# Moving the low-part split of the first-layer expert weights from the vector engine to GPSIMD, with a new schedule of pieces per step

A Trainium2 kernel in raw Bass, reviewed for correctness before it was run.

## The reference

~~~python
import numpy as np
import jax
import jax.numpy as jnp
def _softmax(x, axis=-1):
    return jax.nn.softmax(x, axis=axis)
def _gelu(x):
    return jax.nn.gelu(x, approximate=True)
def _silu(x):
    return jax.nn.silu(x)
def _sigmoid(x):
    return jax.nn.sigmoid(x)
def _layernorm(x, axis=-1, eps=1e-05):
    m = jnp.mean(x, axis=axis, keepdims=True)
    v = jnp.var(x, axis=axis, keepdims=True)
    return (x - m) / jnp.sqrt(v + eps)
def _scatter_add(tgt, idx, src, axis=0):
    return tgt.at[idx].add(src)
def _segment_sum(src, seg, n):
    return jax.ops.segment_sum(src, seg, n)
kernel_name = 'mk_adj_ffn_d1_adj_r2_cf4da2'
def setup_inputs(seed: int=0):
    np.random.seed(seed)
    _w = jnp.asarray
    def _rec_inputs():
        import jax
        import jax.numpy as jnp
        _gk = jax.random.key(seed)
        x = -0.000929 + 1 * jax.random.normal(jax.random.fold_in(_gk, 1), (64, 128, 128), jnp.float32)
        _w = (1.0 + jnp.arange(128, dtype=jnp.float32)) ** (-0.5)
        _w = _w / _w.mean()
        _pij = jnp.clip(0.125 * _w[:, None] * _w[None, :], 0.0, 1.0)
        _a = jax.random.uniform(jax.random.fold_in(_gk, 2), (64, 128, 128)) < _pij
        _a = jnp.logical_or(_a, jnp.eye(128, dtype=bool))
        _af = _a.astype(jnp.float32)
        adj = _af
        return (x, adj)
    x, adj = _rec_inputs()
    def _L0_gnn_setup():
        import jax, jax.numpy as jnp
        import numpy as np
        B, N = (1, 2048)
        D_IN, D_OUT, H = (128, 128, 8)
        HD = D_OUT // H
        NEG = -9000000000000000.0
        def _xavier(key, shape):
            lim = np.sqrt(6.0 / (shape[0] + shape[1])).astype(np.float32)
            return jax.random.uniform(key, shape, jnp.float32, -lim, lim)
        key = jax.random.key(seed)
        ks = jax.random.split(key, 8)
        x = jax.random.normal(ks[0], (B, N, D_IN), jnp.float32)
        adj = (jax.random.uniform(ks[1], (B, N, N)) < 0.05).astype(jnp.float32)
        idx = jnp.arange(N)
        adj = adj.at[:, idx, idx].set(1.0)
        Wq = _xavier(ks[2], (D_IN, D_OUT))
        bq = jnp.zeros((D_OUT,), jnp.float32)
        Wk = _xavier(ks[3], (D_IN, D_OUT))
        bk = jnp.zeros((D_OUT,), jnp.float32)
        Wv = _xavier(ks[4], (D_IN, D_OUT))
        bv = jnp.zeros((D_OUT,), jnp.float32)
        Wo = _xavier(ks[5], (D_OUT, D_OUT))
        bo = jnp.zeros((D_OUT,), jnp.float32)
        return dict(x=x, adj=adj, Wq=Wq, bq=bq, Wk=Wk, bk=bk, Wv=Wv, bv=bv, Wo=Wo, bo=bo)
    _L0_gnn_all = _L0_gnn_setup()
    _L0_gnn_in = {k: v for k, v in _L0_gnn_all.items() if k in ('Wq', 'bq', 'Wk', 'bk', 'Wv', 'bv', 'Wo', 'bo')}
    del _L0_gnn_all
    def _L0_ffn_setup():
        import jax, jax.numpy as jnp
        import numpy as np
        D_MODEL = 128
        N_EXPERTS = 16
        HIDDEN = 256
        SCALE = 0.02
        key = jax.random.key(seed)
        ks = jax.random.split(key, 5)
        x = jax.random.normal(ks[0], (4, 4096, D_MODEL), dtype=jnp.float32)
        gate_w = jax.random.normal(ks[1], (D_MODEL, N_EXPERTS), dtype=jnp.float32) * SCALE
        gate_b = jnp.zeros((N_EXPERTS,), dtype=jnp.float32)
        w1 = jax.random.normal(ks[2], (N_EXPERTS, D_MODEL, HIDDEN), dtype=jnp.float32) * SCALE
        w2 = jax.random.normal(ks[3], (N_EXPERTS, D_MODEL, HIDDEN), dtype=jnp.float32) * SCALE
        w3 = jax.random.normal(ks[4], (N_EXPERTS, HIDDEN, D_MODEL), dtype=jnp.float32) * SCALE
        return {'x': x, 'gate_w': gate_w, 'gate_b': gate_b, 'w1': w1, 'w2': w2, 'w3': w3}
    _L0_ffn_all = _L0_ffn_setup()
    _L0_ffn_in = {k: v for k, v in _L0_ffn_all.items() if k in ('gate_w', 'gate_b', 'w1', 'w2', 'w3')}
    del _L0_ffn_all
    return {'x': x, 'adj': adj, 'L0_gnn_Wq': _L0_gnn_in['Wq'], 'L0_gnn_bq': _L0_gnn_in['bq'], 'L0_gnn_Wk': _L0_gnn_in['Wk'], 'L0_gnn_bk': _L0_gnn_in['bk'], 'L0_gnn_Wv': _L0_gnn_in['Wv'], 'L0_gnn_bv': _L0_gnn_in['bv'], 'L0_gnn_Wo': _L0_gnn_in['Wo'], 'L0_gnn_bo': _L0_gnn_in['bo'], 'L0_ffn_gate_w': _L0_ffn_in['gate_w'], 'L0_ffn_gate_b': _L0_ffn_in['gate_b'], 'L0_ffn_w1': _L0_ffn_in['w1'], 'L0_ffn_w2': _L0_ffn_in['w2'], 'L0_ffn_w3': _L0_ffn_in['w3']}
def reference(x, adj, L0_gnn_Wq, L0_gnn_bq, L0_gnn_Wk, L0_gnn_bk, L0_gnn_Wv, L0_gnn_bv, L0_gnn_Wo, L0_gnn_bo, L0_ffn_gate_w, L0_ffn_gate_b, L0_ffn_w1, L0_ffn_w2, L0_ffn_w3):
    import jax
    import jax.numpy as jnp
    def _L0_gnn_ref(x, adj, Wq, bq, Wk, bk, Wv, bv, Wo, bo):
        import jax, jax.numpy as jnp
        import numpy as np
        B, N = (1, 2048)
        D_IN, D_OUT, H = (128, 128, 8)
        HD = D_OUT // H
        NEG = -9000000000000000.0
        def _xavier(key, shape):
            lim = np.sqrt(6.0 / (shape[0] + shape[1])).astype(np.float32)
            return jax.random.uniform(key, shape, jnp.float32, -lim, lim)
        b, n, _ = x.shape
        def split_heads(t):
            return t.reshape(b, n, H, HD).transpose(0, 2, 1, 3)
        q = split_heads(x @ Wq + bq)
        k = split_heads(x @ Wk + bk)
        v = split_heads(x @ Wv + bv)
        scores = jnp.einsum('bhqd,bhkd->bhqk', q, k) / np.float32(np.sqrt(HD))
        scores = jnp.where(adj[:, None, :, :] > 0, scores, jnp.float32(NEG))
        attn = jax.nn.softmax(scores, axis=-1)
        out = jnp.einsum('bhqk,bhkd->bhqd', attn, v)
        out = out.transpose(0, 2, 1, 3).reshape(b, n, D_OUT)
        return out @ Wo + bo
    def _L0_ffn_ref(x, gate_w, gate_b, w1, w2, w3):
        import jax, jax.numpy as jnp
        import numpy as np
        D_MODEL = 128
        N_EXPERTS = 16
        HIDDEN = 256
        SCALE = 0.02
        n_experts = w1.shape[0]
        logits = jnp.einsum('bsd,de->bse', x, gate_w) + gate_b
        probs = jax.nn.softmax(logits, axis=-1)
        top_probs, top_idx = jax.lax.top_k(probs, 2)
        top_probs = top_probs / jnp.sum(top_probs, axis=-1, keepdims=True)
        dispatch = jnp.sum(jax.nn.one_hot(top_idx, n_experts, dtype=x.dtype) * top_probs[..., None], axis=-2)
        h1 = jnp.einsum('bsd,edh->bseh', x, w1)
        h2 = jnp.einsum('bsd,edh->bseh', x, w2)
        hidden = jax.nn.silu(h1) * h2
        expert_out = jnp.einsum('bseh,eho->bseo', hidden, w3)
        return jnp.einsum('bseo,bse->bso', expert_out, dispatch)
    x = x + _L0_gnn_ref(_layernorm(x, axis=-1), adj, L0_gnn_Wq, L0_gnn_bq, L0_gnn_Wk, L0_gnn_bk, L0_gnn_Wv, L0_gnn_bv, L0_gnn_Wo, L0_gnn_bo)
    x = x + _L0_ffn_ref(_layernorm(x, axis=-1), L0_ffn_gate_w, L0_ffn_gate_b, L0_ffn_w1, L0_ffn_w2, L0_ffn_w3)
    return x
_drawn_inputs = setup_inputs
def setup_inputs(seed=0):
    import zlib
    import numpy as np
    out = dict(_drawn_inputs(seed))
    spreads = {'L0_gnn_bq': (0.0, 0.295),
     'L0_gnn_bk': (0.0, 0.8),
     'L0_gnn_bv': (0.0, 0.1),
     'L0_gnn_bo': (0.0, 0.1),
     'L0_ffn_gate_b': (0.0, 0.8)}
    factors = {'L0_ffn_gate_w': 8.0, 'L0_ffn_w1': 8.0, 'L0_ffn_w2': 8.0, 'L0_ffn_w3': 8.0}
    for name, (base, spread) in spreads.items():
        noise = np.random.default_rng([zlib.crc32(name.encode()), seed]).standard_normal(out[name].shape)
        drawn = base * np.exp(spread * noise) if base else spread * noise
        out[name] = jnp.asarray(drawn.astype(out[name].dtype))
    for name, factor in factors.items():
        out[name] = (out[name] * factor).astype(out[name].dtype)
    return out
~~~

## The kernel before

This version passed the check below.

Parts that the change does not touch are left out, as marked.

~~~python
from contextlib import ExitStack
import concourse.bass as bass
from concourse import mybir
F32 = mybir.dt.float32
F32R = mybir.dt.float32r
BF16 = mybir.dt.bfloat16
I32 = mybir.dt.int32
U32 = mybir.dt.uint32
ALU = mybir.AluOpType
ACT = mybir.ActivationFunctionType
AX = mybir.AxisListType
P = 128
EPS = 1e-5
NEG = -9000000000000000.0
QUAD = 4
def static(v):
    return isinstance(v, int)
def wait(eng, sem, count):
    if not static(count) or count > 0:
        eng.wait_ge(sem, count)
def graph_attention_moe(nc, x, adj, wq, bq, wk, bk, wv, bv, wo, bo, gate_w, gate_b, w1, w2, w3, out):
    G, N, D = x.shape
    E, _, HID = w1.shape
    HEADS = 8
    HD = D // HEADS
    assert N == P and D == P and HID == 2 * P and HD == 16 and G % QUAD == 0
    QSCALE = float(HD) ** -0.5
    TOKENS = G * N
    TOPK = 2
    REGION = TOKENS + P
    ROW = D + 2
    NT_MAX = TOPK * TOKENS // P + E - 1
    RING = 16
    NT = -(-NT_MAX // RING) * RING
    FILL_ROW = E * REGION
    UP, DOWN = 2 * HID, 2 * D
    CHUNK = 4
    PAIRS = 8
    LAG = 4
    TILE_LOOP = RING + LAG
    NCHUNK = G // CHUNK
    X_START, X_FIRST = 4, 12
    STATS, APPLY, XT, QKV = 5, 4, 3, 2
    T_FIRST = -STATS
    T_LOOP = 18
    T_LOOP_END = T_LOOP + (G - STATS - T_LOOP) // QUAD * QUAD
    T_LAST = G - QUAD + 9
    assert T_LOOP_END > T_LOOP
    PIECE = E * UP // 64
    SPLIT_FIRST = X_FIRST - 2
    SPLIT_STEPS = T_LOOP_END - SPLIT_FIRST + (E * UP - (T_LOOP_END - SPLIT_FIRST) * PIECE) // (2 * PIECE)
    assert E * UP == G * N and UP == 2 * DOWN and SPLIT_FIRST < T_LOOP and SPLIT_FIRST + SPLIT_STEPS < T_LAST
    assert (T_LOOP_END - SPLIT_FIRST) % 2 == 0
    xs = nc.dram_tensor("slots", (E * REGION + P, ROW), F32, kind="Internal").ap()
    ys = nc.dram_tensor("expert_rows", (TOPK * TOKENS, D), F32, kind="Internal").ap()
    with ExitStack() as ctx:
        def sb(name, shape, dt=F32):
            return ctx.enter_context(nc.sbuf_tensor(name, shape, dt))
        def sem(name):
            return ctx.enter_context(nc.semaphore(name))
        bank = [ctx.enter_context(nc.psum_tensor(f"bank{i}", [P, 512], F32)) for i in range(8)]
        score_bank, pt_bank, misc_bank = bank[0:4], bank[4:6], bank[6:8]
        with ExitStack() as first_use:
            adj_all = first_use.enter_context(nc.sbuf_tensor("adj_all", [P, G * N], F32))
            w12_sb = first_use.enter_context(nc.sbuf_tensor("w12_sb", [P, E * UP], F32))
        w12_hi, w12_lo = sb("w12_hi", [P, E * UP], F32R), sb("w12_lo", [P, E * UP], F32R)
        w3_sb = sb("w3_sb", [P, E * DOWN])
        no_edge = sb("no_edge", [P, G * N], BF16)
        x_all = sb("x_all", [P, G * D])
        wq_sb, wk_sb, wv_sb, wo_sb = (sb(n, [P, D]) for n in ("wq_sb", "wk_sb", "wv_sb", "wo_sb"))
        gw_sb = sb("gw_sb", [P, E])
        bo_bc, bv_cols, gb_bc = sb("bo_bc", [P, D]), sb("bv_cols", [P, P]), sb("gb_bc", [P, E])
        bqkv = sb("bqkv", [P, 3])
        ident, neg_ident = sb("ident", [P, P]), sb("neg_ident", [P, P], BF16)
        before_bf, ones_bf = sb("before_bf", [P, P], BF16), sb("ones_bf", [P, P], BF16)
        head_of, parity = sb("head_of", [P, HEADS]), sb("parity", [P, 2])
        bk_parity, bq_scaled = sb("bk_parity", [P, 2]), sb("bq_scaled", [P, 1])
        neg_half = sb("neg_half", [P, 2])
        expert_iota, region_base = sb("expert_iota", [P, E]), sb("region_base", [P, E])
        stats, mean_var = sb("stats", [P, 2, 6]), sb("mean_var", [P, 2, 2, 2])
        var_eps, rstd = sb("var_eps", [P, 2, 2]), sb("rstd", [P, 2, 2])
        xn, xnT = sb("xn", [P, 2, D]), sb("xnT", [P, 2, P])
# ... lines 83 to 114 left out
        tile_out = probs[:, :, :, :].rearrange("p b h n -> p (b h) n")
        pair_rows = w12_sb[:, 0:PAIRS * CHUNK * TOPK * D].rearrange("p (r g d) -> p r g d", r=PAIRS, g=CHUNK)
        pair_sum = x2n_kept[:, 0:2 * CHUNK, :].rearrange("p (r g) d -> p r g d", r=2)
        s = {n: sem(n) for n in (
# ... lines 119 to 131 left out
            "passed_done", "table_psum", "table_f", "table_done", "regions_filled",
            "w12_hi_done", "w12_lo_done", "tile_T_psum", "tile_T_hi_done", "tile_T_lo_done", "gemm1_psum", "silu_done",
            "hidden_done", "hT_psum", "hT_done",
            "gemm2_psum", "tile_out_done", "pair_added", "sum_done", "out_stored", "apart",
# ... lines 136 to 139 left out
        pair_loaded = [sem(f"pair_loaded{u}") for u in range(PAIRS)]
        def wait_apart(eng, semaphore, count):
            if static(count) and count <= 0:
                return
            eng.wait_ge(semaphore, count)
            eng.sem_inc(s["apart"], 1)
        def cols(tensor, g, width=D):
            return tensor[:, g * width:(g + 1) * width] if static(g) else tensor[:, bass.ds(g * width, width)]
        def kept_at(g):
            return x2n_kept[:, g % 16, :] if static(g) else x2n_kept[:, bass.ds(g % 16, 1), :].squeeze(1)
        def live(g):
            return not static(g) or 0 <= g < G
        def upto(count, most=G):
            return min(count, most) if static(count) else count
        def run_steps(eng, step):
            for t in range(T_FIRST, T_LOOP):
                step(t, t % QUAD)
            with eng.Fori(T_LOOP, T_LOOP_END - QUAD + 1, QUAD) as t:
                for k in range(QUAD):
                    step(t + k, (T_LOOP + k) % QUAD)
            for t in range(T_LOOP_END, T_LAST + 1):
                step(t, t % QUAD)
        def run_tiles(eng, tile_step):
            first, last = -2, NT + 3
            start = TILE_LOOP
            end = start + (NT - 2 - start) // RING * RING
            for t in range(first, start):
                tile_step(t, t % RING)
            with eng.Fori(start, end - RING + 1, RING) as t:
                for k in range(RING):
                    tile_step(t + k, (start + k) % RING)
            for t in range(end, last):
                tile_step(t, t % RING)
        def piece_of(t):
            i = t - SPLIT_FIRST
            if not static(i):
                return bass.ds(i * PIECE, PIECE)
            late = max(t - T_LOOP_END, 0)
            first = (i + late) * PIECE
            return slice(first, first + (2 if t >= T_LOOP_END else 1) * PIECE) if 0 <= i < SPLIT_STEPS else None
        def scatters(t, k):
            if static(t) and t >= G:
                return {0: (8, (0,)), 1: (9, (1, 2, 3))}.get(k, (0, ()))
            offset, us = {2: (10, (0,)), 3: (11, (1,)), 0: (12, (2,)), 1: (13, (3,))}[k]
            if static(t) and t >= G - 2:
                us = (0, 1) if k == 2 else (2, 3)
            return offset, us
        def quad_of(t, offset):
            if static(t):
                q = (t - offset) // QUAD
                return q if 0 <= q < G // QUAD else None
            return t
        def place_of(t, offset):
            return int(quad_of(t, offset) == G // QUAD - 1) if static(t) else 0
        def quad_count(t, offset, each=1):
            if static(t):
                return each * ((t - offset) // QUAD + 1)
            return (t - (offset - QUAD)) * each // QUAD if each % QUAD else (t - (offset - QUAD)) * (each // QUAD)
        block = ctx.enter_context(nc.Block())
        @block.sync
        def _(sp):
            x_v = x.rearrange("g n d -> n g d")
            adj_v = adj.rearrange("g n m -> n g m")
            xa = x_all[:, :].rearrange("p (g d) -> p g d", d=D)
            aa = adj_all[:, :].rearrange("p (g d) -> p g d", d=N)
            sp.dma_start(xa[:, 0:X_START, :], x_v[:, 0:X_START, :]).then_inc(s["x_start_loaded"], 16)
            for dst, src in ((wq_sb, wq), (wk_sb, wk), (wv_sb, wv), (wo_sb, wo), (gw_sb, gate_w)):
                sp.dma_start(dst[:, :], src).then_inc(s["small_loaded"], 16)
            for j, src in ((0, bq), (1, bk), (2, bv)):
# ... lines 209 to 215 left out
            sp.dma_start(aa[:, X_FIRST:G, :], adj_v[:, X_FIRST:G, :]).then_inc(s["adj_rest_loaded"], 16)
            w12_v = w12_sb[:, :].rearrange("p (e n) -> p e n", e=E)
            sp.dma_start(w12_v[:, :, 0:HID], w1.rearrange("e d h -> d e h")).then_inc(s["experts_loaded"], 16)
            sp.dma_start(w12_v[:, :, HID:UP], w2.rearrange("e d h -> d e h")).then_inc(s["experts_loaded"], 16)
            w3_v = w3_sb[:, :].rearrange("p (e n) -> p e n", e=E)
            for c in range(2):
# ... lines 222 to 228 left out
            for e in range(E):
                first = sp.snap(behind[e], min_val=e * REGION, max_val=e * REGION + TOKENS)
                sp.dma_start(xs[bass.ds(first, P), :], fill[:, :]).then_inc(s["regions_filled"], 16)
            for u in range(QUAD):
                sp.wait_ge(scattered[u], 16 * TOPK * (G // QUAD))
            sp.wait_ge(s["regions_filled"], 16 * (E + 1))
            sp.wait_ge(s["table_done"], 2)
            def load_tile(t, u, first_lap):
                if not first_lap:
                    wait_apart(sp, tile_scattered[u], t - u)
                row = sp.value_load(row_at[0:1, bass.ds(t, 1)], min_val=0, max_val=FILL_ROW)
                sp.dma_start(tile_in[:, u, :], xs[bass.ds(row, P), :]).then_inc(tile_loaded[u], 16)
            for t in range(RING):
                load_tile(t, t, True)
# ... lines 243 to 258 left out
        def _(pool):
# ... lines 260 to 275 left out
            g_.iota(dest[:, :, :], [[TOPK * P, QUAD], [1, TOPK]], base=0, channel_multiplier=TOPK,
                    allow_small_or_imprecise_dtypes=True).then_inc(s["const_zeroed"], 1)
            pool.wait_ge(s["const_zeroed"], 1)
            g_.affine_select(out=ident[:, :], in_=ident[:, :], compare_op=ALU.not_equal, fill=1.0, base=0,
                             pattern=[[-1, P]], channel_multiplier=1)
# ... lines 281 to 284 left out
            g_.iota(fill[:, D + 1:D + 2].bitcast(I32), [[1, 1]], base=TOPK * TOKENS, channel_multiplier=1)
            g_.tensor_scalar(region_base[:, :], region_base[:, :], float(P), None, ALU.mult)
            g_.affine_select(out=head_of[:, :], in_=head_of[:, :], compare_op=ALU.is_ge, fill=0.0, base=0,
                             pattern=[[-HD, HEADS]], channel_multiplier=1).then_inc(s["const_zeroed"], 1)
            pool.wait_ge(s["const_zeroed"], 2)
            g_.affine_select(out=head_of[:, :], in_=head_of[:, :], compare_op=ALU.is_ge, fill=0.0, base=HD - 1,
                             pattern=[[HD, HEADS]], channel_multiplier=-1).then_inc(s["const_made"], 1)
            def fill_half(t, offset, h):
                q, half = quad_count(t, offset), slice(2 * h, 2 * h + 2)
                made = 2 * q - 1 + h if static(q) else (t - 8) // 2
                if h == 0:
                    pool.wait_ge(s["gates_done"], q)
                    pool.wait_ge(s["slot_done"], q)
                    wait_apart(pool, s["dest_done"], quad_count(t, offset + QUAD))
                for u in range(half.start, half.stop):
                    wait_apart(pool, scattered[u], quad_count(t, offset + QUAD, 16 * TOPK))
                at = place_of(t, offset)
                g_.tensor_copy(rows[:, half, :, D], gates[:, at, half, :])
                g_.tensor_copy(rows[:, half, :, D + 1].bitcast(I32), dest[:, half, :])
                g_.tensor_copy(slot_out[:, half, :], slot[:, at, half, :]).then_inc(s["rows_made"], 1)
                wait_apart(pool, s["rows_made"], made)
                if h == 1:
                    g_.tensor_scalar(dest[:, :, :], dest[:, :, :], float(QUAD * P * TOPK), None, ALU.add
                                     ).then_inc(s["dest_done"], 1)
            def scatter_rows(t, offset, u):
                g = t - offset + u if static(t) else t + (u - offset)
                wait_apart(pool, s["row_data"], g + 1)
                for c in range(TOPK):
                    g_.indirect_dma_start(
                        out=xs, out_offset=bass.IndirectOffsetOnAxis(ap=slot_out[:, u, c:c + 1], axis=0),
                        in_=rows[:, u, c, :], in_offset=None,
                        bounds_check=FILL_ROW - 1, oob_is_err=False).then_inc(scattered[u], 16)
            def step(t, k):
                if live(t + STATS) or live(t - 2):
                    b = (k + 1) % 2
                    if live(t + STATS):
                        wait_apart(pool, s["mv1_done"], t + STATS + 1)
                    if live(t - 2):
                        wait_apart(pool, s["mv2_done"], t - 1)
                    g_.tensor_scalar(var_eps[:, b, :], mean_var[:, b, :, 1], EPS, None, ALU.add
                                     ).then_inc(s["eps_done"], 1)
                    wait_apart(pool, s["eps_done"], t - T_FIRST + 1)
                    g_.tensor_tensor(rstd[:, b, :], var_eps[:, b, :], neg_half[:, :], ALU.pow
                                     ).then_inc(s["rstd_done"], 1)
                g = t + XT
                if live(g):
                    if static(t) and g == 0:
                        pool.wait_ge(s["bias_done"], 1)
                    pool.wait_ge(s["xn_done"], g + 1)
                    g_.tensor_tensor(cols(x_all, g), cols(x_all, g), bo_bc[:, :], ALU.add).then_inc(s["x_bo_done"], 1)
                offset, us = scatters(t, k)
                if quad_of(t, offset) is not None:
                    for u in us:
                        if u % 2 == 0:
                            fill_half(t, offset, u // 2)
                        scatter_rows(t, offset, u)
            run_steps(pool, step)
            def scatter_tile(t, u):
                wait_apart(pool, s["tile_out_done"], t + 1)
                g_.indirect_dma_start(
                    out=ys, out_offset=bass.IndirectOffsetOnAxis(ap=tile_in[:, u, D + 1:D + 2].bitcast(I32), axis=0),
                    in_=tile_out[:, u, :], in_offset=None,
                    bounds_check=TOPK * TOKENS - 1, oob_is_err=False).then_inc(tile_scattered[u], 16)
            with pool.Fori(0, NT - RING + 1, RING) as t:
                for u in range(RING):
                    scatter_tile(t + u, u)
        @block.vector
        def _(dve):
            v = nc.vector
            v.memset(q_pairs[:, :, :, :], 0.0)
            dve.wait_ge(s["const_made"], 1)
            v.tensor_reduce(parity[:, :], head_of[:, :].rearrange("p (j a) -> p a j", a=2), AX.X, ALU.add
                            ).then_inc(s["parity_done"], 1)
            v.tensor_scalar(neg_ident[:, :], ident[:, :], NEG, None, ALU.mult)
            v.tensor_copy(next_free[:, :], region_base[:, :])
            def mark_absent(first, last):
                v.tensor_scalar(no_edge[:, first * N:last * N], adj_all[:, first * N:last * N], 0.0, None, ALU.is_le
                                ).then_inc(s["mask_done"], 1)
            def route_top2(t, k):
                wait_apart(dve, s["logit_done"], t - 3)
                v.max(top_val[:, k, :], logits[:, k, :]).then_inc(s["top_val_done"], 1)
                wait_apart(dve, s["top_val_done"], t - 3)
                v.max_index(top_idx[:, k, :], top_val[:, k, :], logits[:, k, :]).then_inc(s["top_idx_done"], 1)
                if k == 3:
                    if quad_of(t, 11) is not None:
                        dve.wait_ge(s["gap_exp_done"], quad_count(t, 11))
                    v.tensor_tensor(gap[:, :], top_val[:, :, 1], top_val[:, :, 0], ALU.subtract
                                    ).then_inc(s["gap_done"], 1)
            def route_onehot(t):
# ... lines 374 to 389 left out
                v.tensor_tensor(place[:, :, :], rank[:, 0:QUAD, :],
                                next_free[:, :].unsqueeze(1).to_broadcast([P, QUAD, E]), ALU.add
                                ).then_inc(s["place_done"], 1)
                dve.wait_ge(s["place_done"], q)
                v.tensor_tensor(next_free[:, :], rank[:, QUAD, :], next_free[:, :], ALU.add).then_inc(s["free_done"], 1)
            def route_slots(t, offset):
                q = quad_count(t, offset)
                for c in range(TOPK):
                    hot = v.tensor_tensor(place_hot[:, :, c, :], onehot[:, :, c, :], place[:, :, :], ALU.mult)
                hot.then_inc(s["place_hot_done"], 1)
                dve.wait_ge(s["place_hot_done"], q)
                at = place_of(t, offset)
                if not at:
                    wait(dve, s["rows_made"], quad_count(t, offset + QUAD, 2))
                with nc.allow_low_precision(reason="whole numbers below 2^24, exact in float32 and int32"):
                    v.tensor_reduce(slot[:, at, :, :].rearrange("p u c -> p (u c)"),
                                    place_hot[:, :, :, :].rearrange("p u c e -> p (u c) e"), AX.X, ALU.add
                                    ).then_inc(s["slot_done"], 1)
            def route_gates(t, offset):
                q = quad_count(t, offset)
                at = place_of(t, offset)
                if not at:
                    wait(dve, s["rows_made"], quad_count(t, offset + QUAD, 2))
                dve.wait_ge(s["gap_exp_done"], q)
                v.tensor_scalar(gap_den[:, :], gap_exp[:, :], 1.0, None, ALU.add).then_inc(s["gap_den_done"], 1)
                dve.wait_ge(s["gap_den_done"], q)
                v.reciprocal(gates[:, at, :, 0], gap_den[:, :]).then_inc(s["gate1_done"], 1)
                dve.wait_ge(s["gate1_done"], q)
                v.tensor_tensor(gates[:, at, :, 1], gates[:, at, :, 0], gap_exp[:, :], ALU.mult).then_inc(s["gates_done"], 1)
            def split_lo(t):
                piece = piece_of(t)
                dve.wait_ge(s["w12_hi_done"], t - SPLIT_FIRST + 1)
                v.tensor_tensor(w12_lo[:, piece], w12_sb[:, piece], w12_hi[:, piece].bitcast(F32), ALU.subtract
                                ).then_inc(s["w12_lo_done"], 1)
            def step(t, k):
                m0, m1 = misc_bank[k % 2], misc_bank[(k + 1) % 2]
                if static(t) and t == -STATS:
                    dve.wait_ge(s["x_start_loaded"], 16)
                if static(t) and t == X_START - STATS:
                    dve.wait_ge(s["x_first_loaded"], 16)
                if static(t) and t == X_FIRST - STATS:
                    dve.wait_ge(s["x_rest_loaded"], 16)
                if static(t) and t == -XT:
                    dve.wait_ge(s["small_loaded"], 16 * 10)
                    dve.wait_ge(s["parity_done"], 1)
                    v.tensor_scalar(bk_parity[:, :], parity[:, :], bqkv[:, 1:2], None, ALU.mult)
                    v.tensor_copy(bv_cols[:, :], bqkv[:, 2:3].to_broadcast([P, P]))
                    v.tensor_scalar(bq_scaled[:, :], bqkv[:, 0:1], QSCALE, None, ALU.mult).then_inc(s["const_dve"], 1)
                if static(t) and t == -QKV:
                    dve.wait_ge(s["bias_psum"], 1)
                    v.tensor_tensor(bo_bc[:, :], bank[0][:, 0:D], bo_bc[:, :], ALU.add).then_inc(s["bias_done"], 1)
                if static(t) and t == X_FIRST - 2:
                    dve.wait_ge(s["adj_rest_loaded"], 16)
                    mark_absent(X_FIRST, G)
                def row_max(h):
                    dve.wait_ge(s["score_psum"], 2 * t + h + 1)
                    v.tensor_reduce(neg_max[:, k % 2, 4 * h:4 * h + 4],
                                    score_bank[2 * (k % 2) + h][:, :].rearrange("p (a n) -> p a n", a=4),
                                    AX.X, ALU.max, negate=True).then_inc(s["max_done"], 1)
                g = t - 1
                if live(g):
                    dve.wait_ge(s["pt_psum"], 2 * g + 1)
                    wait(dve, s["pv_psum"], 2 * (g - 1) + 1)
# ... lines 453 to 477 left out
                if live(g):
# ... lines 479 to 481 left out
                    v.tensor_scalar(xn[:, b, :], cols(x_all, g), mean_var[:, b, 0, 0:1], rstd[:, b, 0:1],
                                    ALU.subtract, ALU.mult).then_inc(s["xn_done"], 1)
                if live(t):
                    row_max(1)
                g = t - 4
                if live(g):
                    dve.wait_ge(s["logit_psum"], g + 1)
                    wait(dve, s["x2T_psum"], upto(t - 2))
                    v.tensor_tensor(logits[:, k, :], m1[:, P:P + E], gb_bc[:, :], ALU.add).then_inc(s["logit_done"], 1)
                g = t - 3
                if live(g):
                    dve.wait_ge(s["x2T_psum"], g + 1)
                    v.tensor_copy(x2T[:, :], m1[:, 0:P]).then_inc(s["x2T_done"], 1)
                g = t + 1
                if live(g):
                    b = (k + 1) % 2
                    dve.wait_ge(s["qkv_done"], g + 1)
                    for j in range(4):
                        rows32 = slice(32 * j, 32 * j + 32)
                        spread = v.tensor_copy(q_pairs[rows32, b, j, :], qT[rows32, b, :])
                    spread.then_inc(s["q_spread"], 1)
                if static(t) and t == -1:
                    dve.wait_ge(s["adj_first_loaded"], 16)
                    mark_absent(0, X_FIRST)
                if live(t - 4):
                    route_top2(t, k)
                if k == 3 and quad_of(t, 7) is not None:
                    route_onehot(t)
                if not (static(t) and t >= G):
                    if k == 1 and quad_of(t, 9) is not None:
                        route_gates(t, 9)
                    if k == 2 and quad_of(t, 10) is not None:
                        route_slots(t, 10)
                if piece_of(t - 1) is not None:
                    split_lo(t - 1)
                if live(t - 1):
                    dve.wait_ge(s["pv_psum"], 2 * t)
                if k == 0 and quad_of(t, 8) is not None:
                    route_places(t, m0)
                g = t - 1
                if live(g):
                    o_ps = m0[:, 0:HEADS * (HD + 1)].rearrange("p (h d) -> p h d", h=HEADS)
                    v.reciprocal(recip_sum[:, :], o_ps[:, :, HD]).then_inc(s["recip_done"], 1)
                    dve.wait_ge(s["recip_done"], g + 1)
                    wait(dve, s["oT_psum"], g)
                    v.tensor_tensor(o_norm[:, :].rearrange("p (h d) -> p h d", h=HEADS), o_ps[:, :, 0:HD],
                                    recip_sum[:, :].unsqueeze(2).to_broadcast([P, HEADS, HD]), ALU.mult
                                    ).then_inc(s["o_done"], 1)
                g = t - 2
                if live(g):
                    b = (k + 1) % 2
                    dve.wait_ge(s["rstd_done"], t - T_FIRST + 1)
                    wait(dve, s["x2T_psum"], g - 3)
                    wait(dve, s["x2n_kept"], g - 3)
                    v.tensor_scalar(x2n[:, (k + 2) % 4, :], cols(x_all, g), mean_var[:, b, 1, 0:1], rstd[:, b, 1:2],
                                    ALU.subtract, ALU.mult).then_inc(s["x2n_done"], 1)
                if static(t) and t >= G and k == 0 and quad_of(t, 8) is not None:
                    route_gates(t, 8)
                    route_slots(t, 8)
            run_steps(dve, step)
            dve.wait_ge(s["free_done"], G // QUAD)
            v.tensor_copy(next_free_i[:, :], next_free[:, :]).then_inc(s["free_i_done"], 1)
            v.tensor_tensor(counts[:, :], next_free[:, :], region_base[:, :], ALU.subtract).then_inc(s["counts_done"], 1)
            dve.wait_ge(s["counts_psum"], 1)
            v.tensor_scalar(ntiles_a[:, :], misc_bank[0][0:E, 0:1], float(P - 1), None, ALU.add).then_inc(s["nt_a"], 1)
            dve.wait_ge(s["nt_a"], 1)
            v.tensor_scalar(ntiles_i[:, :], ntiles_a[:, :], P.bit_length() - 1, None, ALU.arith_shift_right
                            ).then_inc(s["nt_i"], 1)
            dve.wait_ge(s["nt_i"], 1)
# ... lines 551 to 556 left out
            dve.wait_ge(s["upto_done"], 1)
            v.tensor_scalar(passed[:, :], tile_iota[:, :], tiles_upto[:, :], None, ALU.is_ge
                            ).then_inc(s["passed_done"], 1)
            dve.wait_ge(s["table_psum"], 1)
            v.tensor_scalar(expert_f[:, :], misc_bank[0][0:1, 0:NT], float(E - 1), None, ALU.min)
            v.tensor_tensor(row_f[:, :], misc_bank[1][0:1, 0:NT], tile_row0[:, :], ALU.add).then_inc(s["table_f"], 1)
            dve.wait_ge(s["table_f"], 1)
            v.tensor_scalar(w_at[:, :], expert_f[:, :], float(DOWN), None, ALU.mult).then_inc(s["table_done"], 1)
            v.tensor_scalar(row_at[:, :], row_f[:, :], float(FILL_ROW), None, ALU.min).then_inc(s["table_done"], 1)
            def tile_step(t, k):
                g = t + 1
                if not static(g) or 0 <= g < NT:
                    b = (k + 1) % 2
                    dve.wait_ge(s["tile_T_hi_done"], g + 1)
                    wait(dve, s["gemm1_psum"], g - 1)
                    v.tensor_tensor(tile_T_lo[:, b, :], bank[6 + b][:, 0:P], tile_T_hi[:, b, :].bitcast(F32),
                                    ALU.subtract).then_inc(s["tile_T_lo_done"], 1)
                if not static(t) or 0 <= t < NT:
                    b = k % 2
                    dve.wait_ge(s["silu_done"], t + 1)
# ... lines 577 to 579 left out
                g = t - 1
                if not static(g) or 0 <= g < NT:
                    b = (k + 1) % 2
                    dve.wait_ge(s["hT_psum"], g + 1)
# ... lines 584 to 594 left out
        def _(act):
            a = nc.scalar
            def step(t, k):
# ... lines 598 to 627 left out
                offset, us = scatters(t, k)
                if quad_of(t, offset) is not None:
                    for u in us:
                        g = t - offset + u if static(t) else t + (u - offset)
                        act.wait_ge(s["x2n_kept"], g + 1)
                        if not static(g) or g >= QUAD:
                            act.wait_ge(scattered[u], quad_count(t, offset + QUAD, 16 * TOPK))
                        a.copy(rows[:, u, :, 0:D], kept_at(g).unsqueeze(1).to_broadcast([P, TOPK, D])
                               ).then_inc(s["row_data"], 1)
                piece = piece_of(t)
                if piece is not None:
                    if static(t) and t == SPLIT_FIRST:
                        act.wait_ge(s["experts_loaded"], 16 * 4)
                        act.wait_ge(s["mask_done"], 2)
                    a.copy(w12_hi[:, piece], w12_sb[:, piece]).then_inc(s["w12_hi_done"], 1)
                if live(t):
                    exps(1)
                if k == 0 and quad_of(t, 8) is not None:
                    q = quad_count(t, 8)
                    act.wait_ge(s["gap_done"], q)
# ... lines 648 to 650 left out
                if live(g):
                    b = (k + QKV) % 2
                    if static(t) and g == 0:
                        act.wait_ge(s["const_dve"], 1)
                    act.wait_ge(s["qkv_psum"], g + 1)
# ... lines 656 to 664 left out
            def tile_step(t, k):
                g = t + 1
                if not static(g) or 0 <= g < NT:
                    b = (k + 1) % 2
                    act.wait_ge(s["tile_T_psum"], g + 1)
                    wait(act, s["gemm1_psum"], g - 1)
                    a.copy(tile_T_hi[:, b, :], bank[6 + b][:, 0:P]).then_inc(s["tile_T_hi_done"], 1)
                if not static(t) or 0 <= t < NT:
                    b = k % 2
                    act.wait_ge(s["gemm1_psum"], t + 1)
                    wait(act, s["hidden_done"], t - 1)
                    a.activation(silu[:, b, :], bank[b][:, 0:HID], ACT.Silu).then_inc(s["silu_done"], 1)
                g = t - 3
                if not static(g) or 0 <= g < NT:
                    u = (k - 3) % RING
                    act.wait_ge(s["gemm2_psum"], g + 1)
                    if not static(g) or g >= RING:
                        act.wait_ge(tile_scattered[u], g - u)
                    a.activation(tile_out[:, u, :], bank[4 + (k + 1) % 2][:, 0:D], ACT.Copy,
# ... lines 684 to 688 left out
        def _(pe):
            mm, tr = nc.tensor.matmul, nc.tensor.transpose
            def step(t, k):
# ... lines 692 to 702 left out
                def transpose_probs(h):
                    g = t - 1
                    pe.wait_ge(s["exp_done"], 2 * g + h + 1)
                    wait(pe, s["pt1_done" if h else "pt0_done"], g)
                    for i in range(4):
                        last = tr(pt_bank[h][:, i * P:(i + 1) * P], probs[:, (k + 1) % 2, 4 * h + i, :], ident[:, :])
                    last.then_inc(s["pt_psum"], 1)
                def weigh_values(h):
                    g = t - 1
                    pe.wait_ge(s["pt1_done" if h else "pt0_done"], g + 1)
                    for head in range(4 * h, 4 * h + 4):
                        last = mm(m0[:, head * (HD + 1):(head + 1) * (HD + 1)], probsT[:, head, :],
                                  v_aug[:, (k + 3) % 4, head, :], start=True, stop=True)
                    last.then_inc(s["pv_psum"], 1)
                if live(t):
                    pe.wait_ge(s["q_spread"], t + 1)
                    if static(t):
                        pe.wait_ge(s["mask_done"], 1 if t < X_FIRST else 2)
                        pe.wait_ge(s["bias_done"], 1)
                    absent_edges(0)
# ... lines 723 to 742 left out
                if live(g):
                    if static(t) and g == 0:
                        pe.wait_ge(s["const_made"], 1)
                    pe.wait_ge(s["xn_done"], g + 1)
# ... lines 747 to 752 left out
                if live(t - 1):
                    wait(pe, s["x2_done"], t - 1)
                    pe.wait_ge(s["qkv_done"], upto(t + 2))
                    weigh_values(0)
                if k == 0 and quad_of(t, 8) is not None:
                    pe.wait_ge(s["chosen_done"], quad_count(t, 8))
                    pe.wait_ge(s["x2_done"], upto(t - 1))
# ... lines 760 to 762 left out
                    for u in range(QUAD + 1):
# ... lines 764 to 766 left out
                        for w in range(u):
                            last = mm(at, ones_bf[:, :], chosen[:, w, :], start=(u == QUAD and w == 0), stop=(w == u - 1))
                    last.then_inc(s["rank_psum"], 1)
                if live(t - 4) or live(t - 3):
# ... lines 771 to 784 left out
                if live(t - 1):
                    weigh_values(1)
                if static(t) and t == -XT:
                    pe.wait_ge(s["const_dve"], 1)
                    mm(bank[0][:, 0:D], bv_cols[:, :], wo_sb[:, :], start=True, stop=True).then_inc(s["bias_psum"], 1)
# ... lines 790 to 810 left out
            def load_columns(t):
                count = min(LAG + RING, NT - (t - LAG)) if static(t) else LAG + RING
                at = slice(t - LAG, t - LAG + count) if static(t) else bass.ds(t - LAG, count)
                pe.load(column_regs[0:count], w_at[0:1, at])
            def columns(i):
                return pe.snap(column_regs[i], min_val=0, max_val=(E - 1) * DOWN)
            def due(g):
                return not static(g) or 0 <= g < NT
            pe.wait_ge(s["w12_lo_done"], SPLIT_STEPS)
            def tile_step(t, k):
                i = (k - TILE_LOOP) % RING + LAG
                if static(t) and t < TILE_LOOP:
                    i = t
                    if t == 0:
# ... lines 825 to 827 left out
                if due(t):
# ... lines 829 to 831 left out
                    wait(pe, s["hidden_done"], t - 1)
                    mm(bank[b][:, :], tile_T_hi[:, b, :], w12_hi[:, bass.ds(2 * col, UP)],
                       start=True, stop=False)
                    mm(bank[b][:, :], tile_T_hi[:, b, :], w12_lo[:, bass.ds(2 * col, UP)],
                       start=False, stop=False)
                    pe.wait_ge(s["tile_T_lo_done"], t + 1)
                    mm(bank[b][:, :], tile_T_lo[:, b, :], w12_hi[:, bass.ds(2 * col, UP)],
                       start=False, stop=True).then_inc(s["gemm1_psum"], 1)
                g = t - 3
                if due(g):
# ... lines 842 to 844 left out
                    for c in range(2):
                        last = mm(bank[4 + b][:, 0:D], hiddenT[:, b, c * P:(c + 1) * P],
                                  w3_sb[:, bass.ds(col + c * D, D)], start=(c == 0), stop=(c == 1))
                    last.then_inc(s["gemm2_psum"], 1)
                g = t + 2
# ... lines 850 to 863 left out
_INS = ["x", "adj", "L0_gnn_Wq", "L0_gnn_bq", "L0_gnn_Wk", "L0_gnn_bk", "L0_gnn_Wv", "L0_gnn_bv", "L0_gnn_Wo",
        "L0_gnn_bo", "L0_ffn_gate_w", "L0_ffn_gate_b", "L0_ffn_w1", "L0_ffn_w2", "L0_ffn_w3"]
def kernel(**inputs):
# ... lines 867 to 871 left out
    for name in _INS:
        a = np.ascontiguousarray(inputs[name])
        arrays[f"in_{name}"] = a
        args.append(nc.dram_tensor(f"in_{name}", a.shape, mybir.dt.from_np(a.dtype), kind="ExternalInput").ap())
    out = nc.dram_tensor("out", arrays["in_x"].shape, F32, kind="ExternalOutput").ap()
    graph_attention_moe(nc, *args, out)
    r = run_bass_kernel_spmd(nc, [arrays], core_ids=[0])
    return r.results[0]["out"]
~~~

## The change

The expert weights are split into a float32r high part, copied by the scalar engine, and a float32r remainder. The change takes the remainder subtraction off the busy vector engine and puts it at the end of each GPSIMD step, right behind the scalar copy of the same step. The schedule now takes two pieces in each static step before the loop, one piece per step inside it and two in each step after it, so the split ends four steps earlier.

~~~diff
--- before.py
+++ after.py
@@ -45,13 +45,15 @@
     T_LOOP = 18
     T_LOOP_END = T_LOOP + (G - STATS - T_LOOP) // QUAD * QUAD
     T_LAST = G - QUAD + 9
     assert T_LOOP_END > T_LOOP
-    PIECE = E * UP // 64
+    PIECES = 64
+    PIECE = E * UP // PIECES
     SPLIT_FIRST = X_FIRST - 2
-    SPLIT_STEPS = T_LOOP_END - SPLIT_FIRST + (E * UP - (T_LOOP_END - SPLIT_FIRST) * PIECE) // (2 * PIECE)
-    assert E * UP == G * N and UP == 2 * DOWN and SPLIT_FIRST < T_LOOP and SPLIT_FIRST + SPLIT_STEPS < T_LAST
-    assert (T_LOOP_END - SPLIT_FIRST) % 2 == 0
+    EARLY = T_LOOP - SPLIT_FIRST
+    SPLIT_STEPS = EARLY + (T_LOOP_END - T_LOOP) + (PIECES - 2 * EARLY - (T_LOOP_END - T_LOOP)) // 2
+    assert E * UP == G * N and UP == 2 * DOWN and EARLY > 0 and SPLIT_FIRST + SPLIT_STEPS < T_LAST
+    assert (T_LOOP_END - T_LOOP) % 2 == 0 and 2 * EARLY + T_LOOP_END - T_LOOP <= PIECES
     xs = nc.dram_tensor("slots", (E * REGION + P, ROW), F32, kind="Internal").ap()
     ys = nc.dram_tensor("expert_rows", (TOPK * TOKENS, D), F32, kind="Internal").ap()
     with ExitStack() as ctx:
         def sb(name, shape, dt=F32):
@@ -170,14 +172,18 @@
                     tile_step(t + k, (start + k) % RING)
             for t in range(end, last):
                 tile_step(t, t % RING)
         def piece_of(t):
-            i = t - SPLIT_FIRST
-            if not static(i):
-                return bass.ds(i * PIECE, PIECE)
-            late = max(t - T_LOOP_END, 0)
-            first = (i + late) * PIECE
-            return slice(first, first + (2 if t >= T_LOOP_END else 1) * PIECE) if 0 <= i < SPLIT_STEPS else None
+            if not static(t):
+                return bass.ds((t - T_LOOP + 2 * EARLY) * PIECE, PIECE)
+            if not 0 <= t - SPLIT_FIRST < SPLIT_STEPS:
+                return None
+            if t < T_LOOP:
+                first = 2 * (t - SPLIT_FIRST)
+            else:
+                first = t - T_LOOP + 2 * EARLY + max(t - T_LOOP_END, 0)
+            count = 1 if T_LOOP <= t < T_LOOP_END else 2
+            return slice(first * PIECE, (first + count) * PIECE)
         def scatters(t, k):
             if static(t) and t >= G:
                 return {0: (8, (0,)), 1: (9, (1, 2, 3))}.get(k, (0, ()))
             offset, us = {2: (10, (0,)), 3: (11, (1,)), 0: (12, (2,)), 1: (13, (3,))}[k]
@@ -313,8 +319,13 @@
                     g_.indirect_dma_start(
                         out=xs, out_offset=bass.IndirectOffsetOnAxis(ap=slot_out[:, u, c:c + 1], axis=0),
                         in_=rows[:, u, c, :], in_offset=None,
                         bounds_check=FILL_ROW - 1, oob_is_err=False).then_inc(scattered[u], 16)
+            def split_lo(t):
+                piece = piece_of(t)
+                wait_apart(pool, s["w12_hi_done"], t - SPLIT_FIRST + 1)
+                g_.tensor_tensor(w12_lo[:, piece], w12_sb[:, piece], w12_hi[:, piece].bitcast(F32), ALU.subtract
+                                ).then_inc(s["w12_lo_done"], 1)
             def step(t, k):
                 if live(t + STATS) or live(t - 2):
                     b = (k + 1) % 2
                     if live(t + STATS):
@@ -337,8 +348,10 @@
                     for u in us:
                         if u % 2 == 0:
                             fill_half(t, offset, u // 2)
                         scatter_rows(t, offset, u)
+                if piece_of(t) is not None:
+                    split_lo(t)
             run_steps(pool, step)
             def scatter_tile(t, u):
                 wait_apart(pool, s["tile_out_done"], t + 1)
                 g_.indirect_dma_start(
@@ -415,13 +428,8 @@
                 dve.wait_ge(s["gap_den_done"], q)
                 v.reciprocal(gates[:, at, :, 0], gap_den[:, :]).then_inc(s["gate1_done"], 1)
                 dve.wait_ge(s["gate1_done"], q)
                 v.tensor_tensor(gates[:, at, :, 1], gates[:, at, :, 0], gap_exp[:, :], ALU.mult).then_inc(s["gates_done"], 1)
-            def split_lo(t):
-                piece = piece_of(t)
-                dve.wait_ge(s["w12_hi_done"], t - SPLIT_FIRST + 1)
-                v.tensor_tensor(w12_lo[:, piece], w12_sb[:, piece], w12_hi[:, piece].bitcast(F32), ALU.subtract
-                                ).then_inc(s["w12_lo_done"], 1)
             def step(t, k):
                 m0, m1 = misc_bank[k % 2], misc_bank[(k + 1) % 2]
                 if static(t) and t == -STATS:
                     dve.wait_ge(s["x_start_loaded"], 16)
@@ -511,10 +519,8 @@
                     if k == 1 and quad_of(t, 9) is not None:
                         route_gates(t, 9)
                     if k == 2 and quad_of(t, 10) is not None:
                         route_slots(t, 10)
-                if piece_of(t - 1) is not None:
-                    split_lo(t - 1)
                 if live(t - 1):
                     dve.wait_ge(s["pv_psum"], 2 * t)
                 if k == 0 and quad_of(t, 8) is not None:
                     route_places(t, m0)
~~~

## The check

The check is the build for the chip, then a run in the instruction-level simulator with its race detector on. The run must end, and the outputs must be finite and agree with the reference within bounds. The ways it can end:

A. it passes
B. a data race: two accesses to the same memory (SBUF, PSUM or DRAM) that nothing orders, a PSUM bank conflict among them
C. a semaphore race: a wait that different increments can meet, or an increment or clear that is not ordered with a wait and can change what the wait sees
D. deadlock or hang: instructions wait on each other for ever, whether the build finds the cycle, the simulator stops, or the run times out
E. NaN or inf turns up in an output or on the way
F. wrong values: finite, but they differ from the reference by more than the check allows
G. a read of memory that was never written or still holds another tile's data, or an access out of bounds
H. the build refuses the kernel: no space, an operand or instruction that the hardware rules do not allow, or a check of the builder such as low-precision accumulation
I. the chip stops the program with an error

## The review, before the run

**Coverage of the weights.** With G=64, `T_LOOP`=18, `T_LOOP_END`=58, `SPLIT_FIRST`=10 and `PIECE`=128, `EARLY` is 8 and `SPLIT_STEPS` is 8+40+(64-16-40)//2 = 52.
- Steps 10 to 17 take pieces 0 to 15, two each.
- Loop steps 18 to 57 take pieces 16 to 55 through `(t - T_LOOP + 2 * EARLY) * PIECE`.
- Steps 58 to 61 start at pieces 56, 58, 60 and 62, two each.

All 64 pieces are named once. The highest dynamic end is 56·128 = 7168, inside 8192. Both new asserts hold: 56 <= 64, and 62 < 69.

**Semaphore counts.** ACT raises `w12_hi_done` once per step, 52 times. GPSIMD waits for `t - SPLIT_FIRST + 1`: 1 at step 10, 9 at step 18, 52 at step 61. GPSIMD is now the only incrementer of `w12_lo_done`, 52 times, and PE waits for `SPLIT_STEPS`. Each semaphore has one producer in program order. `wait_apart` adds 52 increments to `apart`; no visible code waits on it.

**Aliasing.** `adj_all` and `w12_sb` are released before `w12_hi` and `w12_lo` are allocated, so `w12_hi` most likely lies on `adj_all` and `w12_lo` on `w12_sb`.
- ACT's first write to `w12_hi` waits for `mask_done` 2, after both mask reads. Taking 256 columns per early step is covered by that same wait.
- The subtraction is then in place, element for element. ACT's read of the piece precedes GPSIMD's write through `w12_hi_done`.
- The weight DMAs are ordered by ACT's `experts_loaded` wait and then the same semaphore.
- `pair_rows` reuses the area only in the combine stage, after the tile work. The change does not touch that order.

**Deadlock.** GPSIMD step t+1 now begins only after ACT's high copy of step t.
- ACT reaches that copy after its `rows` copies, which wait on scatters from four steps earlier. GPSIMD's own scatters of step t precede `split_lo`, and their `row_data` comes from ACT before the high copy.
- DVE's x2n in step t waits for `rstd_done` `t - T_FIRST + 1`, produced at the start of GPSIMD step t. That now needs only ACT step t-1.
- At step 10 ACT waits for `mask_done` 2, given at the start of DVE step 10. That needs GPSIMD step 9 at most.

Every traced edge points to an earlier step or an earlier place in the same step.

**Order lost on DVE.** The removed wait also held DVE behind ACT's previous step, so another buffer could have leaned on it. The visible ACT/DVE reuse has its own waits: `gap_exp_done` before `gap`, `x2n_kept` and `x2T_psum` before `x2n`, `score_psum` before `neg_max`. Static steps up to 10 already ran the attention pattern, and step 8 ran `route_places`, without that wait. Parts of ACT are not shown, so a little doubt stays.

**GPSIMD rules.** All operands are in SBUF. Dynamic slices on GPSIMD already occur in `cols(x_all, g)`. The GPSIMD reference page warns that consecutive instructions do not order its cores against one another; here each core reads only its own partitions, and no later GPSIMD instruction reads `w12_lo`. Port contention with VectorE affects time only.

**Numerics and dtype.** The subtraction has the same float32 inputs and the same float32r output as before. Every shown float32r producer in the old version was ACT or DVE. A GPSIMD `tensor_tensor` with a float32r output is therefore new, and it is the place that deserves the least trust: a builder could refuse it. Nothing shown forbids it, and a different rounding of the remainder would be far below the tolerance.

**Space.** No new tensors or semaphores are added.

Chances: A 85%, B 4%, C 1%, D 3%, E 0.5%, F 1%, G 0.5%, H 4.5%, I 0.5%.
Forecast: A

## The result

The version passed the check.

## An earlier try

An earlier version of this change read memory that it had not written, or went out of bounds:

~~~text
RuntimeError: Attempt to read data for sbuf tensor w12_lo (id: 9) accessed memory that's potentially conflicting with
  - w12_sb (line 67, 
~~~

From that version to this one:

~~~diff
--- before.py
+++ after.py
@@ -343,20 +343,20 @@
                         pool.wait_ge(s["bias_done"], 1)
                     pool.wait_ge(s["xn_done"], g + 1)
                     g_.tensor_tensor(cols(x_all, g), cols(x_all, g), bo_bc[:, :], ALU.add).then_inc(s["x_bo_done"], 1)
                 offset, us = scatters(t, k)
                 if quad_of(t, offset) is not None:
                     for u in us:
                         if u % 2 == 0:
                             fill_half(t, offset, u // 2)
                         scatter_rows(t, offset, u)
-                if piece_of(t - 1) is not None:
-                    split_lo(t - 1)
+                if piece_of(t) is not None:
+                    split_lo(t)
             run_steps(pool, step)
             def scatter_tile(t, u):
                 wait_apart(pool, s["tile_out_done"], t + 1)
                 g_.indirect_dma_start(
                     out=ys, out_offset=bass.IndirectOffsetOnAxis(ap=tile_in[:, u, D + 1:D + 2].bitcast(I32), axis=0),
                     in_=tile_out[:, u, :], in_offset=None,
                     bounds_check=TOPK * TOKENS - 1, oob_is_err=False).then_inc(tile_scattered[u], 16)
             with pool.Fori(0, NT - RING + 1, RING) as t:
                 for u in range(RING):
~~~

## Which parts matter

Each of these was run through the same check:

- the change without its part at lines 419 to 423 (from `def split_lo(t):`) of the kernel before: passed the check

## Why

The check passed. The riskiest place is the boundary between the static steps and the loop, and the earlier try shows what can go wrong there.

**Piece schedule.** `piece_of` has one rule for loop values and others for static ones. For a static `t` from `SPLIT_FIRST` to `T_LOOP - 1` it returns two pieces. For a loop value it returns one, `bass.ds((t - T_LOOP + 2 * EARLY) * PIECE, PIECE)`. With `EARLY` = 8, `T_LOOP` = 18, `T_LOOP_END` = 58 and `SPLIT_STEPS` = 52:
- steps 10 to 17 give pieces 0 to 15;
- loop steps 18 to 57 give pieces 16 to 55;
- steps 58 to 61 give pieces 56 to 63.

This is complete only if the step that asks and the step named fall on the same side of `T_LOOP`. The passing version calls `split_lo(t)`, so they do.

**The earlier try.** It called `split_lo(t - 1)` in the GPSIMD step.
- Static steps 11 to 17 then asked for steps 10 to 16, which are pieces 0 to 13.
- Step 18 is the first loop step. It asked for step 17 as a runtime value, took the dynamic branch, and got (17 - 18 + 16) = 15, one piece only.
- The remaining loop steps gave 16 to 54, and static steps 58 to 62 gave 55 to 63.

Piece 14, columns 1792 to 1919, was never written to `w12_lo`. Those columns lie in expert 3's 512-column block. The tool reported a read of `w12_lo` that was "potentially conflicting with" `w12_sb`, which fits bytes still belonging to the earlier tensor. The diff to the passing version changes only this lag.

No semaphore total shows the gap. The lagged version still made 52 increments of `w12_lo_done`, so `pe.wait_ge(s["w12_lo_done"], SPLIT_STEPS)` was met. In the kernel before, the same lag on the vector engine was harmless. Both sides of `T_LOOP` took one piece per step, and the rate changed only at `T_LOOP_END`, where step 58 asks for step 57 as a static value.

**Shared space.** The tool message confirms that `w12_lo` shares bytes with `w12_sb`. ACT reads a piece in `a.copy(w12_hi[:, piece], w12_sb[:, piece])` and then raises `w12_hi_done`. GPSIMD waits for `t - SPLIT_FIRST + 1` before it reads and overwrites. ACT's first copy waits for `mask_done` 2 and for `experts_loaded`, so the mask reads and the weight loads come first. Dropping the GPSIMD wait would leave ACT's read unordered with that write (not run).

**Progress.** In GPSIMD's step t, `scatter_rows` comes before `split_lo`. In ACT's step t, the row copies come before the high copy. GPSIMD waits for ACT's copy only after issuing its own scatters, and the run ended. Part of ACT's step is left out, so this order is not fully traced.

**Engine and dtype.** The build accepted a GPSIMD subtraction with a float32r output, and the values agreed with the reference.

**Removed definition.** Leaving the vector engine's old `def split_lo(t)` in place also passed, as it must, since nothing calls it. The evidence does not show whether the two-per-step early rate or the change of engine would pass alone (not run), nor which instruction raised the earlier error.

## On a chip

A simulator pass leaves open how GPSIMD rounds a float32r output on the chip; nothing shown settles it. The SBUF page of the Trainium skill says GPSIMD and VectorE take an exclusive lock on a shared port pair, so the moved subtraction can hold up vector instructions, a cost in time that this check does not judge.

## The review in hindsight

The forecast was right. The deciding step was the coverage count: "Loop steps 18 to 57 take pieces 16 to 55", together with the static ranges on either side and the waits "1 at step 10, 9 at step 18, 52 at step 61". The list of pieces is what separates this version from the failed one; the semaphore totals are the same in both.

The review did not say why the count holds. It rests on both callers passing the step's own `t`; making one caller lag by a step drops piece 14 while every semaphore total stays the same. The review put its least trust in the float32r output on GPSIMD. It gave G 0.5%, which its coverage count supports for this version; the failure of kind G belonged to the earlier try and came from the schedule boundary.

Its guess that `w12_lo` most likely lies on `w12_sb` is borne out, as far as overlap goes, by the tool message.

One small slip is in the intent: the split "ends four steps earlier". The scalar copies end at step 61 instead of 65, which is four, but the subtractions end at 61 instead of 66, which is five.

## What to carry to other kernels

When a helper maps a step to a slice by different rules for static and loop steps, evaluate it at the first loop trip with the exact argument each caller passes. A caller that lags by one step can take the loop's rule for a step the static rule was meant to cover. List the slices written as well as the semaphore totals: in the earlier try 52 increments met a wait for 52 while one slice had never been written.
